# A change to a kernel

A Trainium2 kernel in Tile for eight cores. Each change is traced through the code before it is run; then its result is given, and at the end why.

## The inputs

From the reference program:

~~~python
kernel_name = 'mk_xattn_ffn_d1_seqx_r2_feb909'
~~~

The reference program's inputs, by name, type and shape, before any split over the cores:

~~~text
x: bfloat16 [8, 512, 512]
ctx_1024: bfloat16 [8, 120, 512]
L0_xattn_Wk: bfloat16 [512, 512]
L0_xattn_Wv: bfloat16 [512, 512]
L0_xattn_bv: bfloat16 [512]
L0_xattn_Wq: bfloat16 [512, 512]
L0_xattn_bq: bfloat16 [512]
L0_xattn_Wo: bfloat16 [512, 512]
L0_xattn_bo: bfloat16 [512]
L0_ffn_Wg: bfloat16 [512, 8]
L0_ffn_bg: bfloat16 [8]
L0_ffn_W1: bfloat16 [8, 512, 512]
L0_ffn_b1: bfloat16 [8, 512]
L0_ffn_W2: bfloat16 [8, 512, 512]
L0_ffn_b2: bfloat16 [8, 512]
~~~

## The kernel

This version passes the check below. Lines that stand in the diff are not repeated here, as marked.

~~~python
from concourse import mybir, bass
import concourse.tile as tile
from concourse.masks import make_identity, make_upper_triangular
from concourse.libnrt import get_dma_mask_from_physical, logical_to_physical_core_id, PhysicalAddress
AF = mybir.ActivationFunctionType
ALU = mybir.AluOpType
AX = mybir.AxisListType
BF = mybir.dt.bfloat16
F16 = mybir.dt.float16
F32 = mybir.dt.float32
# ... lines 11 to 17 stand in the diff
    return {"x": (B, None, None), "ctx_1024": (B, None, None)}
def kp_view(t):
    return t.rearrange("(k p) n -> p k n", p=128)
def fl(a):
    return a.rearrange("p a b -> p (a b)")
def kernel(tc, ins, outs):
    nc = tc.nc
    with (
        tc.sbuf_pool(name="const", bufs=1) as cp,
        tc.sbuf_pool(name="wts", bufs=1) as wp,
        tc.sbuf_pool(name="act", bufs=1) as ap,
        tc.sbuf_pool(name="tmp", bufs=2) as tp,
        tc.tile_pool(name="psum", bufs=2, space=bass.MemoryType.PSUM) as pp,
    ):
        body(tc, nc, ins, outs, cp, wp, ap, tp, pp)
def body(tc, nc, ins, outs, cp, wp, ap, tp, pp):
    out = outs[0]
    PE, DVE, ACT, POOL = nc.tensor, nc.vector, nc.scalar, nc.gpsimd
    names = {"n": 0}
    def ps(tag, dt=F32, shape=(128, 2, 512)):
        names["n"] += 1
        return pp.tile(list(shape), dt, name=f"u{tag}{names['n']}", tag=tag)
    def psT(tag):
        return ps(tag, BF, (128, 4, 512))
# ... lines 42 to 48 stand in the diff
    b1 = cp.tile([128, 8, 512], BF, name="b1")
    b2 = cp.tile([8, 512], BF, name="b2")
    ohT = cp.tile([8, 4, 128], BF, name="ohT")
# ... lines 52 to 64 stand in the diff
            PE.matmul(dst[:, 0:w], lhsT=ones[:, 0:128], rhs=ones[:, 0:w], start=True, stop=True)
    with tc.sbuf_pool(name="attn", bufs=1) as aa, tc.manual_schedule():
        x = aa.tile([128, 4, 512], BF, name="x")
        xv = kp_view(ins["x"][0])
        for g in range(2):
            nc.sync.dma_start(out=x[:, 2 * g:2 * g + 2], in_=xv[:, 2 * g:2 * g + 2])
        ctx = aa.tile([S, 512], BF, name="ctx")
        nc.scalar.dma_start(out=ctx[:], in_=ins["ctx_1024"][0])
        nc.scalar.dma_start(out=wg[:], in_=kp_view(ins["L0_ffn_Wg"]))
# ... lines 74 to 119 stand in the diff
        ctxT = aa.tile([128, 4, S], BF, name="ctxT")
# ... lines 121 to 153 stand in the diff
                for dc in range(4):
                    PE.matmul(p[:, ec, 0:S], lhsT=WT[:, dc, ec * 128:(ec + 1) * 128], rhs=ctxT[:, dc], start=(dc == 0), stop=(dc == 3))
            return p
# ... lines 157 to 255 stand in the diff
        nb2 = ap.tile([128, 4], F32, name="nb2")
        sd2 = ap.tile([128, 4], F32, name="sd2")
        za = ap.tile([128, 4, 8], F32, name="za")
        z = ap.tile([128, 4, 8], F32, name="z")
# ... lines 260 to 310 stand in the diff
    ps, psT, K, ireg, xn2, P, W1, W2, b1, b2, ident, ones, x2, oh, ohT, mp, xp, warm = (
        L[k] for k in "ps psT K ireg xn2 P W1 W2 b1 b2 ident ones x2 oh ohT mp xp warm".split())
    def load(engine, n):
        _, v = nc.values_load_multi_w_load_instructions(ireg[0:1, 0:n], engines=[engine], skip_runtime_bounds_check_because=SAFE)
        return v
    def shapes(eng, specs):
        one = K[eng.engine, 1]
        specs = [[tuple(K[eng.engine, v] if isinstance(v, int) and v > 0 else v for v in d) for d in s] for s in specs]
        specs = [s + [(one, one)] * (4 - len(s)) for s in specs]
        hs = [eng.shape_register(i) for i in range(len(specs))]
        for i in range(0, len(specs), 4):
            eng.move_shape(hs[i:i + 4], specs[i:i + 4])
        return hs
# ... lines 324 to 347 stand in the diff
    def copies(e):
        if e >= 8:
            return
        xds[e] = []
        for g in range(2):
            d = xp.tile([128, 2, 2, 512], BF, name="xd")
# ... lines 354 to 362 stand in the diff
    PT = mp.tile([128, 4, 512], BF, name="PT")
    pt = psT("b")
    for s in range(4):
        for t in range(4):
            PE.transpose(pt[:, s, t * 128:(t + 1) * 128], P[:, t, s * 128:(s + 1) * 128], ident[:])
    po = ps("b", BF, (128, 4, 128))
    for t in range(4):
        PE.transpose(po[0:8, t], oh[:, t], ident[:])
    copies(2)
    copies(3)
    hT = mp.tile([128, 8, 4, 512], BF, name="hT")
    for e in range(8):
        if e == 0:
            ACT.copy(ohT[:], po[0:8])
            DVE.tensor_copy(fl(PT[:, 0:2]), fl(pt[:, 0:2]))
        if e == 1:
            DVE.tensor_copy(fl(PT[:, 2:4]), fl(pt[:, 2:4]))
        if e >= 2:
            copies(e + 2)
        for g in range(2):
            p = ps("ab"[g] if e >= 6 else "b")
            for i in range(2):
                o = p[:, i].shape_from_register(sh_pe[e])
                ic = 2 * g + i
# ... lines 387 to 416 stand in the diff
                t = 2 * g + i
# ... lines 418 to 424 stand in the diff
    pieces = [(h, g) for h in range(2) for g in range(2)]
    with tc.collective(replica_groups=[list(range(8))], shared_outs=[every[:]], sems=4) as cc:
        for arm in tc.SwitchCoreId([ET.Pool, ET.SP], n=256):
            node = int(arm) // 128
            rank = arm.logical % 8
            base = arm.logical - rank
            root = logical_to_physical_core_id(base, node)
            if rank == 0:
                tot = sum(get_dma_mask_from_physical(logical_to_physical_core_id(base + r, node), root).bit_count() for r in range(1, 8))
                cc.wait_entry_barrier(synchronizes=[every[:]])
                for i, (h, g) in enumerate(pieces):
                    ks = slice(2 * g, 2 * g + 2)
                    nc.sync.dma_start(out=outv[:, 0, h, ks], in_=y[:, h, ks])
                    cc.wait_inc(cc.sems[i], tot, acquire=[every[:, :, h, ks]])
                    for k in range(2 * g, 2 * g + 2):
                        nc.sync.dma_start(out=outv[:, 1:8, h, k], in_=every[:, 1:8, h, k])
            else:
                dst = PhysicalAddress.from_phys(root, node_id=node)
                mask = get_dma_mask_from_physical(arm.pa.phys, root)
                for i, (h, g) in enumerate(pieces):
                    ks = slice(2 * g, 2 * g + 2)
                    cc.remote_dma(every[:, rank, h, ks], y[:, h, ks], remote_sem=cc.sems[i], pid=dst.pnc, routing_id=dst.rid, dma_engine_mask=mask)
~~~

## The check

Each version is built for the chip and then run in the instruction-level simulator with its race detector on. The run must end, and the outputs must be finite and agree with the reference within bounds. A version can fail by a data race, a semaphore race, a deadlock, NaN or inf, wrong values, a read of memory that it has not written, or a refusal by the build. The simulator fills memory that was never written with NaN and refuses most reads of bytes that still belong to an earlier tile. Tile gives a tile its slot at its first write; tiles of one tag take their slots in the order in which the code first writes them, while other ready work may be reordered; a deadlock over slots is found when the kernel is built.

## Change 1, to the kernel above

~~~diff
--- before.py
+++ after.py
@@ -11,7 +11,7 @@
 I32 = mybir.dt.int32
 ET = mybir.EngineType
 S = 120
-JP = 1024
+JP = 2560
 SAFE = "counts and prefix sums of a one-hot matrix over 512 tokens, clamped where they are written"
 def input_shard_spec():
     B = ("core_a", "core_b", "hbm")
@@ -42,7 +42,7 @@
     x2 = ap.tile([128, 4, 512], F32, name="x2")
     xn2 = ap.tile([128, 4, 512], BF, name="xn2")
     P = ap.tile([128, 4, 512], BF, name="P")
-    rows = cp.tile([12, 128], BF, name="rows")
+    rows = cp.tile([8, 128], BF, name="rows")
     wg = cp.tile([128, 4, 8], BF, name="wg")
     bg = cp.tile([128, 8], BF, name="bg")
     bo = cp.tile([1, 512], BF, name="bo")
@@ -52,13 +52,12 @@
     W1 = wp.tile([128, 8, 4, 512], BF, name="W1", tag="W1")
     W2 = wp.tile([128, 8, 2, 4, 256], BF, name="W2")
     ireg = ap.tile([1, 24], I32, name="ireg")
+    area = cp.tile([1, 8], F32, name="area")
     ident = cp.tile([128, 128], BF, name="ident")
     ones = cp.tile([128, 512], BF, name="ones")
     iota = cp.tile([128, 512], F16, name="iota")
     rev = cp.tile([128, 8], F32, name="rev")
     ut = cp.tile([128, 128], BF, name="ut")
-    off = cp.tile([128, 9], F32, name="off")
-    z8 = cp.tile([128, 8], F32, name="z8")
     scr = cp.tile([128, 1], F32, name="scr")
     def warm(dst, n, w=512):
         for _ in range(n):
@@ -74,46 +73,46 @@
         W = {}
         for n in ["Wk", "Wq", "Wv", "Wo"]:
             W[n] = aa.tile([128, 4, 512], BF, name="w_" + n)
-            nc.sync.dma_start(out=W[n][:], in_=kp_view(ins["L0_xattn_" + n]))
+            if n == "Wq":
+                nc.sync.dma_start(out=W[n][:], in_=kp_view(ins["L0_xattn_" + n]))
+            else:
+                nc.sync.dma_start_transpose(out=W[n][:], in_=ins["L0_xattn_" + n][:, :])
+        WkT, WvT, WoT = W["Wk"], W["Wv"], W["Wo"]
         DVE.memset(ones[:], 1.0)
         make_identity(nc, ident[:])
-        for i, n in enumerate(["xattn_bq", "xattn_bv", "xattn_bo"]):
+        for i, n in enumerate(["xattn_bq", "xattn_bv"]):
             POOL.dma_start(out=rows[4 * i:4 * i + 4], in_=ins["L0_" + n].rearrange("(c p) -> c p", p=128))
-        DVE.memset(off[:, 0:1], 0.0)
-        DVE.memset(z8[:], 0.0)
+        ab = cp.tile([128, 5, 2], BF, name="ab")
+        epsb = cp.tile([128, 1], F32, name="epsb")
+        DVE.memset(epsb[:], 1e-5)
         DVE.memset(scr[:], 0.0)
-        DVE.memset(b1[:], 0.0)
-        POOL.dma_start(out=b1[0:1], in_=ins["L0_ffn_b1"].rearrange("(a e) n -> a e n", a=1))
+        DVE.memset(ab[:], 0.0)
+        DVE.memset(ab[:, 0, 0:1], 1.0)
         POOL.dma_start(out=bo[:], in_=ins["L0_xattn_bo"].rearrange("(a n) -> a n", a=1))
         POOL.dma_start(out=bg[:], in_=ins["L0_ffn_bg"].rearrange("(a n) -> a n", a=1).broadcast_to([128, 8]))
         POOL.dma_start(out=b2[:], in_=ins["L0_ffn_b2"][:, :])
         make_upper_triangular(nc, ut[:], diag=False)
         POOL.iota(rev[:], [[-1, 8]], base=8, channel_multiplier=0, allow_small_or_imprecise_dtypes=True)
         POOL.iota(iota[:], [[1, 512]], base=0, channel_multiplier=0, allow_small_or_imprecise_dtypes=True)
+        POOL.iota(area[:], [[0, 2], [-512, 4]], base=2048, channel_multiplier=0, allow_small_or_imprecise_dtypes=True)
+        POOL.memset(b1[:], 0.0)
+        POOL.dma_start(out=b1[0:1], in_=ins["L0_ffn_b1"].rearrange("(a e) n -> a e n", a=1))
         for e in range(8):
             nc.sync.dma_start(out=W1[:, e], in_=kp_view(ins["L0_ffn_W1"][e]))
         for h in range(2):
             for e in range(8):
                 nc.sync.dma_start(out=W2[:, e, h], in_=kp_view(ins["L0_ffn_W2"][e])[:, :, 256 * h:256 * h + 256])
         K = {}
-        for eng, vals in [(PE, (1,)), (DVE, (1, 2, 512, 1024)), (ACT, (1, 2, 512, 1024))]:
+        for eng, vals in [(PE, (1,)), (DVE, (1, 2, 512, 1024, JP)), (ACT, (1, 2, 512, 1024, JP))]:
             for v in vals:
                 K[eng.engine, v] = eng.to_reg(v)
-        epsb = cp.tile([128, 1], F32, name="epsb")
-        DVE.memset(epsb[:], 1e-5)
         ACT.preload_act_table_set("natural_log_exp_and_others")
         lnv = ap.tile([128, 4], F32, name="lnv")
         def rstd(dst, var, q):
             ACT.activation(lnv[:, q], var, AF.Ln, bias=epsb[:], scale=1.0)
             ACT.activation(dst[:, q], lnv[:, q], AF.Exp, scale=-0.5)
-        def transposes(p, src):
-            for r in range(4):
-                for c in range(4):
-                    PE.transpose(p[:, c, r * 128:(r + 1) * 128], src[:, r, c * 128:(c + 1) * 128], ident[:])
-        def evac2(d, p):
-            DVE.tensor_copy(fl(d[:, 0:2]), fl(p[:, 0:2]))
-            ACT.copy(fl(d[:, 2:4]), fl(p[:, 2:4]))
-        warm(ps("a")[:, 0], 8)
+        wa = ps("a")
+        warm(wa[:, 0], 5)
         pt = ps("b", BF, (128, 4, 128))
         for c in range(4):
             PE.transpose(pt[:, c, 0:S], ctx[:, c * 128:(c + 1) * 128], ident[0:S, 0:S])
@@ -121,33 +120,40 @@
         ACT.copy(ctxT[:], pt[:, :, 0:S])
         mv1 = ap.tile([128, 4, 2], F32, name="mv1")
         r1 = ap.tile([128, 4], F32, name="r1")
-        nb1 = ap.tile([128, 4], F32, name="nb1")
         for t in range(4):
             st = tp.tile([128, 6], F32, name="st")
             DVE.bn_stats(st[:], x[:, t])
             DVE.bn_aggr(mv1[:, t], st[:])
-        rstd(r1, mv1[:, :, 1], slice(0, 4))
-        DVE.scalar_tensor_tensor(nb1[:], mv1[:, :, 0], -1.0, r1[:], op0=ALU.mult, op1=ALU.mult)
         pxT = psT("b")
-        transposes(pxT, x)
+        for r in range(4):
+            for c in range(4):
+                PE.transpose(pxT[:, c, r * 128:(r + 1) * 128], x[:, r, c * 128:(c + 1) * 128], ident[:])
         xT = aa.tile([128, 4, 512], BF, name="xT")
         ACT.copy(fl(xT[:, 0:2]), fl(pxT[:, 0:2]))
+        rstd(r1, mv1[:, :, 1], slice(0, 4))
         ACT.copy(fl(xT[:, 2:4]), fl(pxT[:, 2:4]))
-        xn = aa.tile([128, 4, 512], BF, name="xn")
-        for t in range(2):
-            DVE.tensor_scalar(xn[:, t], x[:, t], mv1[:, t, 0:1], r1[:, t:t + 1], op0=ALU.subtract, op1=ALU.mult)
-        for t in range(2, 4):
-            ACT.activation(xn[:, t], x[:, t], AF.Identity, bias=nb1[:, t:t + 1], scale=r1[:, t:t + 1])
-        pw = psT("a")
-        transposes(pw, W["Wk"])
-        WkT = aa.tile([128, 4, 512], BF, name="WkT")
-        evac2(WkT, pw)
+        stat = ap.tile([128, 4, 2], BF, name="stat")
+        DVE.tensor_scalar_mul(stat[:, :, 0], mv1[:, :, 0], -1.0)
+        DVE.scalar_tensor_tensor(stat[:, :, 1], mv1[:, :, 1], 1e-5, r1[:], op0=ALU.add, op1=ALU.mult)
+        isq = 1.0 / (512.0 ** 0.5)
+        r1s = ap.tile([128, 4], F32, name="r1s")
+        DVE.tensor_scalar_mul(r1s[:], r1[:], isq)
         pr = ps("b", BF, (128, 4, 128))
-        PE.transpose(pr[:, 0, 0:12], rows[:], ident[0:12, 0:12])
-        colb = cp.tile([128, 12], F32, name="colb")
-        DVE.tensor_copy(colb[:], pr[:, 0, 0:12])
-        colbb = cp.tile([128, 12], BF, name="colbb")
-        DVE.tensor_copy(colbb[:], pr[:, 0, 0:12])
+        PE.transpose(pr[:, 0, 0:8], rows[0:8], ident[0:8, 0:8])
+        colb = cp.tile([128, 8], F32, name="colb")
+        DVE.tensor_copy(colb[:], pr[:, 0, 0:8])
+        DVE.tensor_copy(ab[:, 1:5, 1], pr[:, 0, 0:4])
+        pcs = ps("a")
+        for dc in range(4):
+            PE.matmul(pcs[:, 0, 0:8], lhsT=ones[:, 0:128], rhs=wg[:, dc], start=(dc == 0), stop=(dc == 3))
+        cs = cp.tile([128, 8], F32, name="cs")
+        DVE.tensor_copy(cs[:], pcs[:, 0, 0:8])
+        warm(pcs[:, 1], 1)
+        statT = ap.tile([2, 4, 128], BF, name="statT")
+        pst = ps("b", BF, (128, 4, 128))
+        for t in range(4):
+            PE.transpose(pst[0:2, t], stat[:, t], ident[:])
+        DVE.tensor_copy(statT[:], pst[0:2])
         def proj(WT, tag):
             p = ps(tag, F32, (128, 4, 128))
             for ec in range(4):
@@ -157,99 +163,81 @@
         pk = proj(WkT, "a")
         kpT = aa.tile([128, 4, S], BF, name="kpT")
         DVE.tensor_copy(kpT[:], pk[:, :, 0:S])
-        pxn = psT("b")
-        transposes(pxn, xn)
-        xnT = aa.tile([128, 4, 512], BF, name="xnT")
-        evac2(xnT, pxn)
         pA = ps("a", F32, (128, 2, 4, 128))
+        warm(fl(pA[:, 1]), 3, 384)
         for dc in range(4):
             for ec in range(4):
                 PE.matmul(pA[:, 0, dc, 0:S], lhsT=W["Wq"][:, ec, dc * 128:(dc + 1) * 128], rhs=kpT[:, ec], start=(ec == 0), stop=(ec == 3))
-        for ec in range(4):
-            PE.matmul(pA[0:1, 1, 0, 0:S], lhsT=colbb[:, ec:ec + 1], rhs=kpT[:, ec], start=(ec == 0), stop=(ec == 3))
         A = aa.tile([128, 4, S], BF, name="A")
         DVE.tensor_copy(A[:], pA[:, 0, :, 0:S])
-        crow = aa.tile([1, S], BF, name="crow")
-        ACT.copy(crow[:], pA[0:1, 1, 0, 0:S])
-        isq = 1.0 / (512.0 ** 0.5)
-        pwv = psT("b")
-        transposes(pwv, W["Wv"])
-        psc = ps("a", F32, (128, 2, 4, 128))
+        for ec in range(4):
+            PE.matmul(pA[0:2, 1, 0, 0:S], lhsT=ab[:, 1 + ec], rhs=kpT[:, ec], start=(ec == 0), stop=False)
+        psc = ps("b", F32, (128, 2, 4, 128))
+        warm(psc[:, 1, 3], 6, 128)
+        for dc in range(4):
+            PE.matmul(pA[0:2, 1, 0, 0:S], lhsT=ab[:, 0], rhs=A[:, dc], start=False, stop=(dc == 3))
+        crow = aa.tile([2, S], BF, name="crow")
+        DVE.tensor_copy(crow[:], pA[0:2, 1, 0, 0:S])
         for t in range(4):
             o = psc[:, t // 2, t % 2, 0:S]
             for dc in range(4):
-                PE.matmul(o, lhsT=xnT[:, dc, t * 128:(t + 1) * 128], rhs=A[:, dc], start=(dc == 0), stop=False)
-            PE.matmul(o, lhsT=ones[0:1, 0:128], rhs=crow[:], start=False, stop=True)
-        WvT = aa.tile([128, 4, 512], BF, name="WvT")
-        ACT.copy(fl(WvT[:, 2:4]), fl(pwv[:, 2:4]))
+                PE.matmul(o, lhsT=xT[:, dc, t * 128:(t + 1) * 128], rhs=A[:, dc], start=(dc == 0), stop=False)
+            PE.matmul(o, lhsT=statT[:, t], rhs=crow[:], start=False, stop=True)
         mx = ap.tile([128, 4], F32, name="mx")
         nmx = ap.tile([128, 4], F32, name="nmx")
         sm = ap.tile([128, 4], F32, name="sm")
         rs = ap.tile([128, 4], F32, name="rs")
         pbf = aa.tile([128, 4, 120], F32, name="pbf")
         pb = aa.tile([128, 4, 128], BF, name="pb")
+        pv = proj(WvT, "a")
+        vpT = aa.tile([128, 4, S], BF, name="vpT")
         for g in range(2):
             gs = slice(2 * g, 2 * g + 2)
             DVE.tensor_reduce(mx[:, gs], psc[:, g, 0:2, 0:S], axis=AX.X, op=ALU.max)
-            DVE.tensor_scalar_mul(nmx[:, gs], mx[:, gs], -isq)
+            DVE.scalar_tensor_tensor(nmx[:, gs], mx[:, gs], -1.0, r1s[:, gs], op0=ALU.mult, op1=ALU.mult)
             for t in range(2 * g, 2 * g + 2):
-                ACT.activation(pbf[:, t], psc[:, g, t % 2, 0:S], AF.Exp, bias=nmx[:, t:t + 1], scale=isq, accum_out=sm[:, t:t + 1])
-            if g == 0:
-                DVE.tensor_copy(fl(WvT[:, 0:2]), fl(pwv[:, 0:2]))
-        pv = proj(WvT, "b")
+                ACT.activation(pbf[:, t], psc[:, g, t % 2, 0:S], AF.Exp, bias=nmx[:, t:t + 1], scale=r1s[:, t:t + 1], accum_out=sm[:, t:t + 1])
+        DVE.tensor_tensor(vpT[:], pv[:, :, 0:S], colb[:, 4:8].unsqueeze(2).to_broadcast([128, 4, S]), op=ALU.add)
         for g in range(2):
             gs = slice(2 * g, 2 * g + 2)
             DVE.reciprocal(rs[:, gs], sm[:, gs])
             for t in range(2 * g, 2 * g + 2):
                 DVE.tensor_scalar(pb[:, t, 0:S], pbf[:, t], rs[:, t:t + 1], None, op0=ALU.mult)
-        vpT = aa.tile([128, 4, S], BF, name="vpT")
-        DVE.tensor_tensor(vpT[:], pv[:, :, 0:S], colb[:, 4:8].unsqueeze(2).to_broadcast([128, 4, S]), op=ALU.add)
-        pT = ps("a", BF, (128, 4, 128))
-        for t in range(4):
-            PE.transpose(pT[0:S, t, :], pb[:, t, 0:S], ident[:])
-        pbT = aa.tile([S, 4, 128], BF, name="pbT")
-        ACT.copy(pbT[:], pT[0:S])
-        pwo = psT("b")
-        transposes(pwo, W["Wo"])
-        WoT = aa.tile([128, 4, 512], BF, name="WoT")
-        evac2(WoT, pwo)
-        pU = ps("b", F32, (128, 4, 128))
-        for ec in range(4):
-            for hc in range(4):
-                PE.matmul(pU[:, ec, 0:8], lhsT=W["Wo"][:, hc, ec * 128:(ec + 1) * 128], rhs=wg[:, hc], start=(hc == 0), stop=(hc == 3))
-        for hc in range(4):
-            PE.matmul(pU[0:1, 0, 8:16], lhsT=colbb[:, 8 + hc:9 + hc], rhs=wg[:, hc], start=(hc == 0), stop=(hc == 3))
-        for dc in range(4):
-            PE.matmul(pU[:, 1, 8:16], lhsT=ones[:, 0:128], rhs=wg[:, dc], start=(dc == 0), stop=(dc == 3))
-        U = aa.tile([128, 4, 8], BF, name="U")
-        ACT.copy(U[:], pU[:, :, 0:8])
-        boWg = aa.tile([1, 8], BF, name="boWg")
-        ACT.copy(boWg[:], pU[0:1, 0, 8:16])
-        cs = cp.tile([128, 8], F32, name="cs")
-        DVE.tensor_copy(cs[:], pU[:, 1, 8:16])
         pvo = ps("b", F32, (128, 2, 512))
+        warm(pvo[:, 1], 2)
         for ec in range(4):
             PE.matmul(pvo[0:S, 0], lhsT=vpT[:, ec], rhs=WoT[:, ec], start=(ec == 0), stop=False)
         PE.matmul(pvo[0:S, 0], lhsT=ones[0:1, 0:S], rhs=bo[:], start=False, stop=True)
-        for ec in range(4):
-            PE.matmul(pvo[0:S, 1, 0:8], lhsT=vpT[:, ec], rhs=U[:, ec], start=(ec == 0), stop=False)
-        PE.matmul(pvo[0:S, 1, 0:8], lhsT=ones[0:1, 0:S], rhs=boWg[:], start=False, stop=True)
+        pT = ps("a", BF, (128, 4, 128))
+        for t in range(4):
+            PE.transpose(pT[0:S, t, :], pb[:, t, 0:S], ident[:])
+        pbT = aa.tile([S, 4, 128], BF, name="pbT")
         vo = aa.tile([S, 520], BF, name="vo")
-        DVE.tensor_copy(vo[:, 0:256], pvo[0:S, 0, 0:256])
-        ACT.copy(vo[:, 256:512], pvo[0:S, 0, 256:512])
-        ACT.copy(vo[:, 512:520], pvo[0:S, 1, 0:8])
+        ACT.copy(pbT[:], pT[0:S])
+        DVE.tensor_copy(vo[:, 0:512], pvo[0:S, 0])
+        pvT = ps("b", F32, (128, 4, 128))
+        for hc in range(4):
+            for ec in range(4):
+                PE.matmul(pvT[:, hc, 0:S], lhsT=WoT[:, ec, hc * 128:(hc + 1) * 128], rhs=vpT[:, ec], start=(ec == 0), stop=False)
+            PE.matmul(pvT[:, hc, 0:S], lhsT=bo[:, hc * 128:(hc + 1) * 128], rhs=ones[0:1, 0:S], start=False, stop=True)
+        voT = aa.tile([128, 4, S], BF, name="voT")
+        ACT.copy(voT[:], pvT[:, :, 0:S])
         px = [ps("a"), ps("a")]
         for t in range(4):
             PE.matmul(px[t // 2][:, t % 2], lhsT=ident[:], rhs=x[:, t], start=True, stop=False)
         for t in range(4):
             PE.matmul(px[t // 2][:, t % 2], lhsT=pbT[:, t], rhs=vo[:, 0:512], start=False, stop=True)
         pz = ps("b", F32, (128, 2, 512))
+        for hc in range(4):
+            PE.matmul(pz[0:S, 1, 0:8], lhsT=voT[:, hc], rhs=wg[:, hc], start=(hc == 0), stop=(hc == 3))
+        ACT.copy(vo[:, 512:520], pz[0:S, 1, 0:8])
+        ppz = ps("b", F32, (128, 2, 512))
+        warm(ppz[:, 1], 2)
         for t in range(4):
             o = pz[:, 0, 8 * t:8 * t + 8]
             for dc in range(4):
                 PE.matmul(o, lhsT=xT[:, dc, t * 128:(t + 1) * 128], rhs=wg[:, dc], start=(dc == 0), stop=False)
             PE.matmul(o, lhsT=pbT[:, t], rhs=vo[:, 512:520], start=False, stop=True)
-        ppz = ps("b", F32, (128, 2, 512))
         warm(ppz[:, 1], 14)
         mv2 = ap.tile([128, 4, 2], F32, name="mv2")
         r2 = ap.tile([128, 4], F32, name="r2")
@@ -260,51 +248,74 @@
         gm = ap.tile([128, 4], F32, name="gm")
         gi = ap.tile([128, 4], F32, name="gi")
         oh = ap.tile([128, 4, 8], BF, name="oh")
-        for t in range(5):
-            if t < 4:
-                st = tp.tile([128, 6], F32, name="st")
-                DVE.bn_stats(st[:], px[t // 2][:, t % 2])
-                DVE.bn_aggr(mv2[:, t], st[:])
-                q = slice(t, t + 1)
-                rstd(r2, mv2[:, t, 1:2], q)
-                DVE.scalar_tensor_tensor(nb2[:, q], mv2[:, t, 0:1], -1.0, r2[:, q], op0=ALU.mult, op1=ALU.mult)
-                ACT.activation(xn2[:, t], px[t // 2][:, t % 2], AF.Identity, bias=nb2[:, q], scale=r2[:, q])
-                DVE.scalar_tensor_tensor(sd2[:, q], mv2[:, t, 1:2], 1e-5, r2[:, q], op0=ALU.add, op1=ALU.mult)
+        lt = ap.tile([128, 4, 8], BF, name="lt")
+        def bn(t):
+            st = tp.tile([128, 6], F32, name="st")
+            DVE.bn_stats(st[:], px[t // 2][:, t % 2])
+            return st
+        def pair_stats(g):
+            gs = slice(2 * g, 2 * g + 2)
+            sts = [bn(2 * g), bn(2 * g + 1)]
+            for i in range(2):
+                DVE.bn_aggr(mv2[:, 2 * g + i], sts[i][:])
+            rstd(r2, mv2[:, gs, 1], gs)
+        def pair_gate(g):
+            gs = slice(2 * g, 2 * g + 2)
+            ts = range(2 * g, 2 * g + 2)
+            DVE.scalar_tensor_tensor(nb2[:, gs], mv2[:, gs, 0], -1.0, r2[:, gs], op0=ALU.mult, op1=ALU.mult)
+            DVE.scalar_tensor_tensor(sd2[:, gs], mv2[:, gs, 1], 1e-5, r2[:, gs], op0=ALU.add, op1=ALU.mult)
+            for t in ts:
+                ACT.activation(xn2[:, t], px[g][:, t % 2], AF.Identity, bias=nb2[:, t:t + 1], scale=r2[:, t:t + 1])
+            for t in ts:
                 DVE.scalar_tensor_tensor(za[:, t], cs[:], mv2[:, t, 0:1], pz[:, 0, 8 * t:8 * t + 8], op0=ALU.mult, op1=ALU.subtract)
-                DVE.scalar_tensor_tensor(z[:, t], bg[:], sd2[:, q], za[:, t], op0=ALU.mult, op1=ALU.subtract)
-            if t > 0:
-                u = t - 1
-                q = slice(u, u + 1)
-                DVE.tensor_reduce(gm[:, q], z[:, u], axis=AX.X, op=ALU.max)
-                DVE.scalar_tensor_tensor(za[:, u], z[:, u], gm[:, q], rev[:], op0=ALU.is_equal, op1=ALU.mult)
-                DVE.tensor_reduce(gi[:, q], za[:, u], axis=AX.X, op=ALU.max)
-                DVE.tensor_scalar(oh[:, u], rev[:], gi[:, q], None, op0=ALU.is_equal)
+            for t in ts:
+                DVE.scalar_tensor_tensor(z[:, t], bg[:], sd2[:, t:t + 1], za[:, t], op0=ALU.mult, op1=ALU.subtract)
+            for t in ts:
+                DVE.tensor_reduce(gm[:, t:t + 1], z[:, t], axis=AX.X, op=ALU.max)
+            for t in ts:
+                DVE.scalar_tensor_tensor(za[:, t], z[:, t], gm[:, t:t + 1], rev[:], op0=ALU.is_equal, op1=ALU.mult)
+            for t in ts:
+                DVE.tensor_reduce(gi[:, t:t + 1], za[:, t], axis=AX.X, op=ALU.max)
+            for t in ts:
+                DVE.tensor_scalar(oh[:, t], rev[:], gi[:, t:t + 1], None, op0=ALU.is_equal)
+            for t in ts:
+                DVE.tensor_scalar(lt[:, t], rev[:], gi[:, t:t + 1], None, op0=ALU.is_lt)
+        pair_stats(0)
+        pair_stats(1)
+        pair_gate(0)
+        pair_gate(1)
         for g in range(2):
             ACT.copy(fl(x2[:, 2 * g:2 * g + 2]), fl(px[g][:]))
         ACT.activation(scr[:], scr[:], AF.Gelu)
         pfx = ppz[:, 0, 0:32].rearrange("p (t e) -> p t e", e=8)
-        pn = ppz[:, 0, 32:40]
-        for t in range(4):
-            PE.matmul(pn, lhsT=ones[:, 0:128], rhs=oh[:, t], start=(t == 0), stop=(t == 3))
-        PE.matmul(ppz[:, 0, 0:32], lhsT=ut[:], rhs=oh[:].rearrange("p t e -> p (t e)"), start=True, stop=False)
-        for t in range(3):
-            PE.matmul(pfx[:, t + 1:4], lhsT=ones[:, 0:128], rhs=oh[:, t:t + 1].to_broadcast([128, 3 - t, 8]), start=False, stop=(t == 2))
-        DVE.tensor_tensor_scan(off[:, 1:9], z8[:], pn, 0.0, op0=ALU.add, op1=ALU.add)
+        pn = ppz[0:1, 0, 32:40]
+        pof = ppz[0:1, 0, 40:48]
+        for t in range(4):
+            PE.matmul(pfx[:, 0:4], lhsT=ones[:, 0:128], rhs=lt[:, t:t + 1].to_broadcast([128, 4, 8]), start=(t == 0), stop=False)
+            if t < 3:
+                PE.matmul(pfx[:, t + 1:4], lhsT=ones[:, 0:128], rhs=oh[:, t:t + 1].to_broadcast([128, 3 - t, 8]), start=False, stop=False)
+        PE.matmul(ppz[:, 0, 0:32], lhsT=ut[:], rhs=oh[:].rearrange("p t e -> p (t e)"), start=False, stop=True)
+        for t in range(4):
+            PE.matmul(pn, lhsT=ones[:, 0:1], rhs=oh[:, t], start=(t == 0), stop=(t == 3))
+        for t in range(4):
+            PE.matmul(pof, lhsT=ones[:, 0:1], rhs=lt[:, t], start=(t == 0), stop=(t == 3))
         t3 = ap.tile([128, 4, 8], F32, name="t3")
-        DVE.tensor_tensor(t3[:], pfx, off[:, 0:8].unsqueeze(1).to_broadcast([128, 4, 8]), op=ALU.add)
-        DVE.tensor_tensor(t3[:], t3[:], oh[:], op=ALU.mult)
+        DVE.tensor_tensor(t3[:], pfx, oh[:], op=ALU.mult)
         slot = ap.tile([128, 4], F32, name="slot")
         DVE.tensor_reduce(slot[:], t3[:], axis=AX.X, op=ALU.add)
         for t in range(4):
             DVE.tensor_scalar(P[:, t], iota[:], slot[:, t:t + 1], None, op0=ALU.is_equal)
-        DVE.tensor_scalar(ireg[:, 0:8], ppz[0:1, 0, 32:40], 1.0, None, op0=ALU.max)
-        DVE.tensor_scalar(ireg[:, 8:16], off[0:1, 0:8], 511.0, None, op0=ALU.min)
+        DVE.tensor_scalar(ireg[:, 0:8], pn, 1.0, None, op0=ALU.max)
+        DVE.tensor_scalar(ireg[:, 8:16], pof, 511.0, None, op0=ALU.min)
         st0 = ap.tile([1, 8], F32, name="st0")
-        DVE.tensor_scalar(st0[:], off[0:1, 0:8], 512.0, None, op0=ALU.add)
-        DVE.scalar_tensor_tensor(ireg[:, 16:24], ppz[0:1, 0, 32:40], 0.5, st0[:], op0=ALU.is_gt, op1=ALU.mult)
+        DVE.tensor_tensor(st0[:], pof, area[:], op=ALU.add)
+        DVE.scalar_tensor_tensor(ireg[:, 16:24], pn, 0.5, st0[:], op0=ALU.is_gt, op1=ALU.mult)
     with tc.sbuf_pool(name="moe", bufs=1) as mp, tc.sbuf_pool(name="xd", bufs=8) as xp:
+        y = ap.tile([128, 2, 4, 256], BF, name="y")
         with tc.manual_schedule():
-            y = moe(tc, nc, locals())
+            M = moe(tc, nc, locals())
+        with tc.manual_schedule(engines={ET.PE}):
+            layer2(tc, nc, locals(), M)
         gather(tc, nc, out, wp, y)
 def moe(tc, nc, L):
     PE, DVE, ACT = L["PE"], L["DVE"], L["ACT"]
@@ -324,24 +335,29 @@
     v = load(ET.PE, 8)
     sh_pe = shapes(PE, [[(1, n)] for n in v])
     v = load(ET.DVE, 24)
-    spec = []
-    for e in range(0, 8, 2):
-        spec += [[(1, v[e]), (v[8 + e], 2), (512, 2)], [(1, v[e]), (512, 2), (1024, 2)]]
-    for e in range(8):
-        spec += [[(1, v[e]), (0, 2), (512, 2)], [(1, v[e]), (v[16 + e], 2), (JP, 2)]]
-    sh_d = shapes(DVE, spec)
-    v = load(ET.Activation, 16)
-    spec = []
-    for e in range(1, 8, 2):
-        spec += [[(1, v[e]), (v[8 + e], 2), (512, 2)], [(1, v[e]), (512, 2), (1024, 2)]]
-    for e in range(8):
-        spec += [[(1, v[e]), (512, 2)]]
-    sh_a = shapes(ACT, spec)
+    cp_in, cp_out, cm_in, cm_out, gl = {}, {}, {}, {}, {}
+    def shapes_of(eng, v, odd):
+        spec = []
+        for e in range(odd, 8, 2):
+            spec += [[(1, v[e]), (v[8 + e], 2), (512, 2)], [(1, v[e]), (512, 2), (1024, 2)]]
+        for e in range(odd, 8, 2):
+            spec += [[(1, v[e]), (0, 2), (512, 2)], [(1, v[e]), (v[16 + e], 2), (JP, 2)]]
+        if eng is ACT:
+            spec += [[(1, v[e]), (512, 2)] for e in range(8)]
+        hs = shapes(eng, spec)
+        for i, e in enumerate(range(odd, 8, 2)):
+            cp_in[e], cp_out[e] = hs[2 * i:2 * i + 2]
+            cm_in[e], cm_out[e] = hs[8 + 2 * i:10 + 2 * i]
+        for i, h in enumerate(hs[16:]):
+            gl[i] = h
+    shapes_of(DVE, v, 0)
+    v = load(ET.Activation, 24)
+    shapes_of(ACT, v, 1)
     xps = []
     for g in range(2):
         p = ps("a")
-        for c in range(2):
-            for t in range(4):
+        for t in range(4):
+            for c in range(2):
                 PE.matmul(p[:, c], lhsT=xn2[:, t, (2 * g + c) * 128:(2 * g + c + 1) * 128], rhs=P[:, t], start=(t == 0), stop=(t == 3))
         xps.append(p)
     xds = {}
@@ -354,9 +370,9 @@
             src = fl(xps[g][:]).unsqueeze(1).to_broadcast([128, 2, 1024])
             dst = d[:].rearrange("p c j n -> p (c j n)")
             if e % 2 == 0:
-                DVE.tensor_copy(dst.shape_from_register(sh_d[e + 1]), src.shape_from_register(sh_d[e]))
+                DVE.tensor_copy(dst.shape_from_register(cp_out[e]), src.shape_from_register(cp_in[e]))
             else:
-                ACT.activation(dst.shape_from_register(sh_a[e]), src.shape_from_register(sh_a[e - 1]), AF.Copy)
+                ACT.activation(dst.shape_from_register(cp_out[e]), src.shape_from_register(cp_in[e]), AF.Copy)
             xds[e].append(d)
     copies(0)
     copies(1)
@@ -387,30 +403,41 @@
                 PE.matmul(o, lhsT=b1[:, e, ic * 128:(ic + 1) * 128], rhs=ones[:, 0:512].shape_from_register(sh_pe[e]), start=True, stop=False)
                 for dc in range(4):
                     PE.matmul(o, lhsT=W1[:, e, dc, ic * 128:(ic + 1) * 128], rhs=xds[e][dc // 2][:, dc % 2, 1].shape_from_register(sh_pe[e]), start=False, stop=(dc == 3))
-            ACT.activation(fl(hT[:, e, 2 * g:2 * g + 2]).shape_from_register(sh_a[8 + e]), fl(p[:]).shape_from_register(sh_a[8 + e]), AF.Gelu)
-    y = L["ap"].tile([128, 2, 4, 256], BF, name="y")
+            ACT.activation(fl(hT[:, e, 2 * g:2 * g + 2]).shape_from_register(gl[e]), fl(p[:]).shape_from_register(gl[e]), AF.Gelu)
+    return dict(sh_pe=sh_pe, cm_in=cm_in, cm_out=cm_out, hT=hT, PT=PT)
+def layer2(tc, nc, L, M):
+    PE, DVE, ACT = L["PE"], L["DVE"], L["ACT"]
+    ps, W2, b2, ident, x2, ohT, mp, warm = (L[k] for k in "ps W2 b2 ident x2 ohT mp warm".split())
+    sh_pe, cm_in, cm_out, hT, PT = (M[k] for k in "sh_pe cm_in cm_out hT PT".split())
+    y = L["y"]
+    ysT, made = [], [[], []]
     for h in range(2):
-        ysT = mp.tile([128, 2, JP], BF, name=f"ysT{h}")
-        for e in range(8):
-            p = ps("ab"[e % 2])
-            for c in range(2):
-                o = p[:, c].shape_from_register(sh_pe[e])
-                for ic in range(4):
-                    PE.matmul(o, lhsT=W2[:, e, h, ic, c * 128:(c + 1) * 128], rhs=hT[:, e, ic].shape_from_register(sh_pe[e]), start=(ic == 0), stop=(ic == 3))
-            DVE.tensor_copy(fl(ysT[:]).shape_from_register(sh_d[9 + 2 * e]), fl(p[:]).unsqueeze(1).to_broadcast([128, 2, 1024]).shape_from_register(sh_d[8 + 2 * e]))
+        ysT.append(mp.tile([128, 2, JP], BF, name=f"ysT{h}"))
+    def expert(h, e):
+        p = ps("ab"[e % 2])
+        for c in range(2):
+            o = p[:, c].shape_from_register(sh_pe[e])
+            for ic in range(4):
+                PE.matmul(o, lhsT=W2[:, e, h, ic, c * 128:(c + 1) * 128], rhs=hT[:, e, ic].shape_from_register(sh_pe[e]), start=(ic == 0), stop=(ic == 3))
+        src = fl(p[:]).unsqueeze(1).to_broadcast([128, 5 - e % 4, 1024]).shape_from_register(cm_in[e])
+        dst = ysT[h][:, :, 512 * (e % 4):JP].shape_from_register(cm_out[e])
+        i = DVE.tensor_copy(dst, src) if e % 2 == 0 else ACT.activation(dst, src, AF.Copy)
+        for j, k in enumerate(made[h]):
+            if (e - j) % 4:
+                tc.declare_no_dep(i.ins, k.ins, reason="they write columns of different experts, and different unread areas")
+        made[h].append(i)
+    def half(h):
         ys = mp.tile([128, 4, 256], BF, name=f"ys{h}")
         pt = ps("a", BF, (128, 4, 256))
+        pc = [ps("b"), ps("a")]
         for s in range(4):
             for c in range(2):
-                PE.transpose(pt[:, s, c * 128:(c + 1) * 128], ysT[:, c, 512 + s * 128:512 + (s + 1) * 128], ident[:])
-        for g in range(2):
-            ACT.copy(fl(ys[:, 2 * g:2 * g + 2]), fl(pt[:, 2 * g:2 * g + 2]))
-        pc = []
-        for g in range(2):
-            p = ps("ba"[g])
-            pc.append(p)
+                PE.transpose(pt[:, s, c * 128:(c + 1) * 128], ysT[h][:, c, 2048 + s * 128:2048 + (s + 1) * 128], ident[:])
+        for g in range(2):
             for i in range(2):
-                PE.matmul(p[:, i, 0:256], lhsT=ohT[:, 2 * g + i], rhs=b2[:, 256 * h:256 * h + 256], start=True, stop=False)
+                PE.matmul(pc[g][:, i, 0:256], lhsT=ohT[:, 2 * g + i], rhs=b2[:, 256 * h:256 * h + 256], start=True, stop=False)
+        DVE.tensor_copy(fl(ys[:, 0:2]), fl(pt[:, 0:2]))
+        ACT.copy(fl(ys[:, 2:4]), fl(pt[:, 2:4]))
         for g in range(2):
             p = pc[g]
             for i in range(2):
@@ -418,7 +445,10 @@
                 for s in range(4):
                     PE.matmul(p[:, i, 0:256], lhsT=PT[:, s, t * 128:(t + 1) * 128], rhs=ys[:, s], start=False, stop=(s == 3))
             DVE.tensor_tensor(y[:, h, 2 * g:2 * g + 2], p[:, :, 0:256], x2[:, 2 * g:2 * g + 2, 256 * h:256 * h + 256], op=ALU.add)
-    return y
+    for h in range(2):
+        for e in range(8):
+            expert(h, e)
+        half(h)
 def gather(tc, nc, out, wp, y):
     every = wp.tile([128, 8, 2, 4, 256], BF, name="every", tag="W1")
     outv = out.rearrange("r (k p) (h n) -> p r h k n", p=128, h=2)
~~~

### Trace

1. The diff, hunk by hunk.
 - `JP` becomes 2560, `rows` [8,128]; `area` added; `off`, `z8` removed.
 - Wk, Wv, Wo load through `dma_start_transpose` on sync; `ab` and `epsb` set early; `b1` memset moves to POOL; K gains JP.
 - LayerNorm 1 folds into scores: `stat`, `statT`, two-row `crow`, `r1s`. PSUM tag order changes.
 - Gate logits come from `voT`; statistics go in pairs; `lt` matmuls replace the scan.
 - DVE and ACT share shape registers by parity of e; xps loops swap.
 - `layer2` splits off, with `declare_no_dep` and copies on both engines into `ysT`.

2. Weights. The removed transposes gave WT[p,c,row] = W[row, 128c+p]. The new tile is [128,4,512] from a 512x512 DRAM tensor, the same order if column chunks fill the middle dimension. The Trainium skill demands HWDGE, SBUF destination, 2-byte dtype and a partition count that is a multiple of 16; sync, bf16 and 128 meet these. All three are on one queue, so two transposing streams never coexist. The builder's three-dimensional form is not printed.

3. Scores. Does folding keep the value? `stat` is (-mean, (var+eps)*r1 = sd). `crow` row 0 comes from `lhsT=ab[:, 0]`, column 0 ones, giving the sum over d of A; row 1 comes from `ab[:, 1 + ec]` column 1, bq, giving bq·k. Score = x·A - mean·sumA + sd·bqk; times `r1s` = r1*isq this is the old value, since sd*r1 = 1. `nmx` is -mx*r1s with r1 positive. The arithmetic agrees.

4. Accumulation in `pA[0:2, 1, 0, 0:S]`. The three warm matmuls into bank 1 precede ec=0, whose start clears. Between ec=3 and the `ab[:, 0]` matmuls only `psc` is warmed, in another tile. `pA[:, 0]` is the other bank. The partial sum survives. In `psc`, t=0 finishes before t=1 starts in the same bank, and started groups clear bits, not data.

5. PSUM slots. Tag b in first-write order: pt, pxT, pr, pst, psc, pvo, pvT, pz, ppz. pvT takes psc's slot after the Exps; pz takes pvo's after `DVE.tensor_copy(vo[:, 0:512]...)`; ppz takes pvT's after `ACT.copy(voT[:]...)`. Tag a: wa, pcs, pk, pA, pv, pT, px0, px1. px0 waits for `vpT`, px1 for `pbT`. Each release depends only on PE work already earlier in order: `vpT` needs pv, `pbT` needs pT. No cycle appears.

6. Gate. voT = WoT^T·vpT + bo, then times wg gives vo·wg in `pz[0:S, 1, 0:8]`, copied to `vo[:, 512:520]` before the pbT matmul reads it. pz bank 1 and bank 0 are separate. `cs` is now produced from `pcs` earlier, before its use in `za`.

7. Pair statistics. `st` has two slots: two `bn`, two `bn_aggr`, then the next pair. `za[:, t]` is rewritten only after `z[:, t]` read it, on one engine. Fine.

8. Offsets. rev = 8-e, so `is_lt` gives 1 where e exceeds the chosen expert; summed over tokens this is the offset of e. In pfx, t=0 with start covers all 32 columns, and `ut` closes the group. pn and pof then run one after another in the bank; their starts touch only bits of completed groups. Each DVE op has one PSUM input.

9. `ysT` addresses. `area[e]` = 2048-512*(e%4). For e=0 base 0, second copy at 2048+off. For e=5 base 512, step off+1536, again 2048+off. For e=7 base 1536, step off+512. An empty expert has step 0, n=1, and stays at its base. The first copy uses at most 512 columns from the base, below 2048. c=1 adds JP. Counts sum to 512, so columns 2048 to 2559 are all written. Element counts: source (5-e%4)*1024, destination 2*(2560-512*(e%4)); e=3 gives 2048 both.

10. Registers. hs has 8 copy, then 8 combine, then for ACT 8 gelu shapes: 24, which the old DVE list also had. `cm_out[e]` uses K[..., 2560], added for DVE and ACT. ACT now loads 24 values, so `v[16 + e]` exists.

11. Are the undeclared-order writes disjoint? Experts e and j with e-j not a multiple of 4 use different scratch areas and different slots. Equal area (0 and 4, 1 and 5) keeps the dependency and is also the same engine. Bytes do not overlap.

12. Does the reader of columns 2048 onwards wait for all eight? The static ranges shrink within 0..3 and 4..7, so no later write of a group fully covers an earlier one; write 4 covers 0 to 3. Waiting on 4 to 7 implies the rest: 0 and 2 precede 4 and 6 on DVE, and 1 and 3 precede 5 and 7 on ACT, with the kept e-4 dependency giving completion. If the tracker instead kept only the newest writer per byte, write 7 would hide 4 and 6. That behaviour is not printed; the ranges look shaped for whole-cover replacement.

13. Layer 2 slots. Tag a: experts 0,2,4,6, pt, pc1; pt takes 4's slot, pc1 takes 6's. Tag b: 1,3,5,7, pc0. First writes follow that order on PE. h=1 expert 0 needs the `ys` copies, expert 2 the y add, both fed by earlier PE work.

14. `pt` is BF (128,4,256), 2048 bytes, one bank, read by DVE and ACT. The Trainium skill says two engines reading one bank and quadrant collide. Tile's bank tracker serializes such a pair within a tensor, and `declare_no_dep` names only the ysT copies. Closed.

15. Space. `ysT` grows 12 KiB. Printed during moe: PT 4, hT 32, ysT 20, ys 4, xd 32, W1 32, W2 32, x2/xn2/P/y 20, const about 14: near 190 KiB of about 208 (taking `every` to share the W1 slot). It fits.

16. Weighing. No printed line yields a fault. The riskiest access is the read of `ysT[h][:, c, 2048 + ...]` after unordered DVE and ACT writes; a race there is possible only under one tracker behaviour, and the kept `(e - j) % 4` dependencies with shrinking ranges close it otherwise. The transpose DMA's layout is the second risk. The forecast is a pass.

Verdict before the run: it passes the check (chance of passing: 75 in 100).

### Result

The version passed the check.

## Why change 1 passed

A near version failed with a data race:

~~~text
concourse.bass_interp.WorkerRaceCondition: Worker process crashed during simulation: 1 (exit code 1), 2 (exit code 1), 3 (exit code 1), 4 (exit code 1), 5 (exit code 1), 6 (exit code 1), 7 (exit code 1), 8 (exit code 1)
Worker 1 raised bass_rust.RaceCondition: Single-core race (core 0)
WRITE(ysT0_1026) without proper synchronization with prior op WRITE(ysT0_1026) which is DVE instruction #98, but this WRITE is only synchronized with DVE instructions through #97.
[cut]
~~~

From that version to this one (the hunks that bear on the fault; 4 others are left out):

~~~diff
--- before.py
+++ after.py
@@ -12,5 +12,5 @@
 ET = mybir.EngineType
 S = 120
-JP = 1536
+JP = 2560
 SAFE = "counts and prefix sums of a one-hot matrix over 512 tokens, clamped where they are written"
 def input_shard_spec():
@@ -94,4 +95,5 @@
         POOL.iota(rev[:], [[-1, 8]], base=8, channel_multiplier=0, allow_small_or_imprecise_dtypes=True)
         POOL.iota(iota[:], [[1, 512]], base=0, channel_multiplier=0, allow_small_or_imprecise_dtypes=True)
+        POOL.iota(area[:], [[0, 2], [-512, 4]], base=2048, channel_multiplier=0, allow_small_or_imprecise_dtypes=True)
         POOL.memset(b1[:], 0.0)
         POOL.dma_start(out=b1[0:1], in_=ins["L0_ffn_b1"].rearrange("(a e) n -> a e n", a=1))
@@ -306,8 +308,7 @@
         DVE.tensor_scalar(ireg[:, 0:8], pn, 1.0, None, op0=ALU.max)
         DVE.tensor_scalar(ireg[:, 8:16], pof, 511.0, None, op0=ALU.min)
-        for base, lo in [(512.0, 16), (1024.0, 24)]:
-            st0 = ap.tile([1, 8], F32, name=f"st{lo}")
-            DVE.tensor_scalar(st0[:], pof, base, None, op0=ALU.add)
-            DVE.scalar_tensor_tensor(ireg[:, lo:lo + 8], pn, 0.5, st0[:], op0=ALU.is_gt, op1=ALU.mult)
+        st0 = ap.tile([1, 8], F32, name="st0")
+        DVE.tensor_tensor(st0[:], pof, area[:], op=ALU.add)
+        DVE.scalar_tensor_tensor(ireg[:, 16:24], pn, 0.5, st0[:], op0=ALU.is_gt, op1=ALU.mult)
     with tc.sbuf_pool(name="moe", bufs=1) as mp, tc.sbuf_pool(name="xd", bufs=8) as xp:
         y = ap.tile([128, 2, 4, 256], BF, name="y")
@@ -419,11 +420,10 @@
             for ic in range(4):
                 PE.matmul(o, lhsT=W2[:, e, h, ic, c * 128:(c + 1) * 128], rhs=hT[:, e, ic].shape_from_register(sh_pe[e]), start=(ic == 0), stop=(ic == 3))
-        src = fl(p[:])
-        if e % 2 == 0:
-            i = DVE.tensor_copy(ysT[h][:, :, 512:JP].shape_from_register(cm_out[e]), src.unsqueeze(1).to_broadcast([128, 2, 1024]).shape_from_register(cm_in[e]))
-        else:
-            i = ACT.activation(fl(ysT[h][:]).shape_from_register(cm_out[e]), src.unsqueeze(1).to_broadcast([128, 3, 1024]).shape_from_register(cm_in[e]), AF.Copy)
-        for j in made[h]:
-            tc.declare_no_dep(i.ins, j.ins, reason="they write columns of different experts, and junk of their own engine that nothing reads")
+        src = fl(p[:]).unsqueeze(1).to_broadcast([128, 5 - e % 4, 1024]).shape_from_register(cm_in[e])
+        dst = ysT[h][:, :, 512 * (e % 4):JP].shape_from_register(cm_out[e])
+        i = DVE.tensor_copy(dst, src) if e % 2 == 0 else ACT.activation(dst, src, AF.Copy)
+        for j, k in enumerate(made[h]):
+            if (e - j) % 4:
+                tc.declare_no_dep(i.ins, k.ins, reason="they write columns of different experts, and different unread areas")
         made[h].append(i)
     def half(h):
~~~

The easiest place to break is the group of eight copies into one `ysT[h]` tile. Each copy writes its expert's columns twice: the real ones at 2048 plus the offset, and an unread set at its base. `declare_no_dep` removes the order that Tile would otherwise add between the two, so every pair declared that way must have disjoint bytes or be ordered in some other way.

In the near version all pairs were declared independent. The DVE copies for e = 0, 2, 4, 6 all started at `ysT[h][:, :, 512:JP]`, so their unread columns overlapped at 512; the ACT copies likewise overlapped at 0. The message reports a write to `ysT0` not synchronized with the write of DVE instruction #98. It does not name the later writer, but the ACT copies' unread columns end below 512 and the real columns of all experts are disjoint, so only another DVE copy shares bytes with a DVE copy. Which two experts they are is not shown; 0 and 2 are the likely pair.

Here `512 * (e % 4)` gives bases 0, 512, 1024 and 1536, each unread area at most 512 wide, and `area` makes the step land at 2048 plus the offset. Experts 0 and 4 still share an area, but `if (e - j) % 4:` leaves that pair's dependency in place. The rule follows from the message and that overlap: for the race detector, same-engine order on DVE does not excuse an unsynchronized write after write. For read after write, the Trainium skill says that the VectorE drain is not a data-visibility fence.

On a chip. No chip run of this version is shown, and a pass in the simulator leaves that open.

The trace in hindsight. The forecast was right. Steps 9 and 11 decided it: disjoint areas for residues 0 to 3, real columns from 2048, and a kept dependency for experts four apart. Step 16 called the PE read of columns 2048 onwards the riskiest access; the near run broke earlier, on a write after write that step 11 covers. The pass settles, for the simulator, step 12's doubt about a tracker that keeps only the newest writer, which was a guess about unprinted behaviour. It also settles step 2, which rested on the unprinted three-dimensional form of `dma_start_transpose`, and the partial sum of space in step 15.

To carry over. Where `declare_no_dep` covers copies that also write unread columns, check that those columns are disjoint for every declared pair, same-engine pairs included, and that any pair sharing an area keeps its dependency.
